# A change to a kernel

A Trainium2 kernel in raw Bass for eight cores. Each change is traced through the code before it is run; then its result is given, and at the end why.

## The inputs

From the reference program:

~~~python
kernel_name = 'mk_seq_preln_d1_jaxref_2048_332231'
def setup_inputs(seed: int = 0):
    np.random.seed(seed)
    _w = jnp.asarray
    def _L0_attn_setup():
        import jax, jax.numpy as jnp
        import numpy as np
        B, S, QD = (2, 4096, 2048)
        H, D = (32, 64)
        INNER = H * D
        key = jax.random.key(seed)
        ks = jax.random.split(key, 6)
        scale = 1.0 / np.sqrt(QD)
        return {'hidden_states': jax.random.normal(ks[0], (B, S, QD), dtype=jnp.float32), 'Wq': jax.random.normal(ks[1], (QD, INNER), dtype=jnp.float32) * scale, 'Wk': jax.random.normal(ks[2], (QD, INNER), dtype=jnp.float32) * scale, 'Wv': jax.random.normal(ks[3], (QD, INNER), dtype=jnp.float32) * scale, 'Wo': jax.random.normal(ks[4], (INNER, QD), dtype=jnp.float32) * (1.0 / np.sqrt(INNER)), 'bo': jax.random.normal(ks[5], (QD,), dtype=jnp.float32) * 0.01}
    _L0_attn_in = _L0_attn_setup()
    def _L0_ffn_setup():
        import jax, jax.numpy as jnp
        import numpy as np
        E, TOP_K, D, H = (8, 2, 2048, 1408)
        B, S = (2, 2048)
        key = jax.random.key(seed)
        ks = jax.random.split(key, 8)
        x = jax.random.normal(ks[0], (B, S, D), dtype=jnp.float32)
        gate_w = jax.random.normal(ks[1], (E, D), dtype=jnp.float32) * (1.0 / np.sqrt(D))
        gate_b = jax.random.normal(ks[2], (E,), dtype=jnp.float32) * 0.01
        bias = jnp.zeros((E,), dtype=jnp.float32)
        w1 = jax.random.normal(ks[3], (E, H, D), dtype=jnp.float32) * (1.0 / np.sqrt(D))
        b1 = jax.random.normal(ks[4], (E, H), dtype=jnp.float32) * 0.01
        w2 = jax.random.normal(ks[5], (E, D, H), dtype=jnp.float32) * (1.0 / np.sqrt(H))
        b2 = jax.random.normal(ks[6], (E, D), dtype=jnp.float32) * 0.01
        return {'x': x, 'gate_w': gate_w, 'gate_b': gate_b, 'bias': bias, 'w1': w1, 'b1': b1, 'w2': w2, 'b2': b2}
    _L0_ffn_in = _L0_ffn_setup()
    _d = {
        "L0_attn_hidden_states": _L0_attn_in["hidden_states"],
        "L0_attn_Wq": _L0_attn_in["Wq"],
        "L0_attn_Wk": _L0_attn_in["Wk"],
        "L0_attn_Wv": _L0_attn_in["Wv"],
        "L0_attn_Wo": _L0_attn_in["Wo"],
        "L0_attn_bo": _L0_attn_in["bo"],
        "L0_ffn_gate_w": _L0_ffn_in["gate_w"],
        "L0_ffn_gate_b": _L0_ffn_in["gate_b"],
        "L0_ffn_bias": _L0_ffn_in["bias"],
        "L0_ffn_w1": _L0_ffn_in["w1"],
        "L0_ffn_b1": _L0_ffn_in["b1"],
        "L0_ffn_w2": _L0_ffn_in["w2"],
        "L0_ffn_b2": _L0_ffn_in["b2"],
    }
    _x0 = _d["L0_attn_hidden_states"]
    _d["L0_attn_hidden_states"] = jax.random.normal(jax.random.fold_in(jax.random.key(seed), 1), (1, 8192, 2048), dtype=_x0.dtype)
    del _x0
    return _d
~~~

## The kernel

This version passes the check below. Parts that the changes do not touch are left out, as marked.

~~~python
import contextlib
import numpy as np
import ml_dtypes
import concourse.bass as bass
import concourse.mybir as mybir
from concourse.bass_utils import run_bass_kernel_spmd
F32 = mybir.dt.float32
BF16 = mybir.dt.bfloat16
I32 = mybir.dt.int32
U32 = mybir.dt.uint32
AF = mybir.ActivationFunctionType
ALU = mybir.AluOpType
AX = mybir.AxisListType
NCORES = 8
TOK = 1024
NTT = TOK // 128
D = 2048
NDT = D // 128
NPAIR = 16
FF = 1408
NHT = 11
NE = 8
KV_TOK = 8192
NKT = KV_TOK // 128
NG = NKT // 4
NB = 2 * NTT + NE - 1
EPS = 1e-5
FC = [(0, 512), (512, 1024), (1024, 1408)]
HG = [(0, 4), (4, 8), (8, 11)]
FAR = 1000000.0
def build_nc():
    nc = bass.Bass("TRN2", target_bir_lowering=False,
                   dynamic_dma_scratch_size=16384)
    def din(name, shape, dt=F32):
        return nc.dram_tensor(name, shape, dt, kind="ExternalInput").ap()
    def dtmp(name, shape, dt=BF16):
        return nc.dram_tensor(name, shape, dt, kind="Internal").ap()
    xr = din("xr", [TOK, D])
    xt = din("xt", [NKT, 128, D])
# ... lines 40 to 53 left out
    out = nc.dram_tensor("out", [TOK, D], F32, kind="ExternalOutput").ap()
# ... lines 55 to 60 left out
    xct = dtmp("xct", [NTT, 128, D])
    xn2 = dtmp("xn2", [TOK, D])
    RW = nc.alloc_sbuf_tensor("RW", [128, 65536], BF16)
    RX = nc.alloc_sbuf_tensor("RX", [128, 16384], BF16)
    RM = nc.alloc_sbuf_tensor("RM", [128, 10272], F32)
    RB = nc.alloc_sbuf_tensor("RB", [128, 1024], F32)
    cb = nc.alloc_sbuf_tensor("cb", [128, 512], BF16)
    cf = nc.alloc_sbuf_tensor("cf", [128, 162], F32)
    gw = nc.alloc_sbuf_tensor("gw", [128, NDT * NE], BF16)
    std = nc.alloc_sbuf_tensor("std", [128, NKT], F32)
    mv = nc.alloc_sbuf_tensor("mv", [128, 2], F32)
    rstd = nc.alloc_sbuf_tensor("rstd", [128, NKT], F32)
    st = nc.alloc_sbuf_tensor("st", [128, 24], F32)
    ve = nc.alloc_sbuf_tensor("ve", [128, 8], F32)
    sd = nc.alloc_sbuf_tensor("sd", [128, 8], F32)
    gbb = nc.alloc_sbuf_tensor("gbb", [128, 16], F32)
    PS = nc.alloc_psum_tensor("PS", [128, 4096], F32)
    def bank(b, n=512):
        return PS[:, 512 * b:512 * b + n]
    def bank16(b):
        return PS[:].bitcast(BF16)[:, 1024 * b:1024 * b + 1024]
# ... lines 82 to 84 left out
    ones = cb[:, 384:512]
# ... lines 86 to 89 left out
    eps_c = cf[:, 146:147]
    teps_c = cf[:, 147:148]
    rm16 = RM[:].bitcast(BF16)
    def wspace(s, n=8192):
        return RW[:, 8192 * s:8192 * s + n]
    def xc_slot(n):
        return RX[:, 2048 * (n % 8):2048 * (n % 8) + 2048]
    def xt_slot(n):
        return RM[:, 2048 * (n % 2):2048 * (n % 2) + 2048]
    def mean_bc(n):
        return RM[:, 4096 + 128 * (n % 2):4096 + 128 * (n % 2) + 128]
    xsum = RM[:, 4352:4480]
    qsum = RM[:, 4480:4608]
    def xpart(k):
        return rm16[:, 9216 + 128 * k:9216 + 128 * k + 128]
    def qpart(k):
        return rm16[:, 9600 + 128 * k:9600 + 128 * k + 128]
    def k_slot(q, t):
        o = 12288 + 512 * (4 * (q % 2) + t)
        return rm16[:, o:o + 512]
    def v_slot(q, t):
        o = 12288 + 4096 + 520 * (4 * (q % 2) + t)
        return rm16[:, o:o + 520]
    v_all = rm16[:, 16384:16384 + 4160]
    thr = RB[:, 0:1024]
    def xcT(dt, c):
        return RW[:, 0:16384].rearrange("p (t k) -> p t k", t=NTT)[
            :, 4 * c:4 * c + 4, 128 * dt:128 * dt + 128]
    def wq_pair(p):
        return RW[:, 16384 + 2048 * p:16384 + 2048 * p + 2048]
    def wo_pair(p):
        o = 49152 + 2048 * p if p < 8 else 16384 + 2048 * (p - 8)
        return RW[:, o:o + 2048]
    def attnT(p):
        return RX[:, 1024 * p:1024 * p + 1024]
    def x1_tile(t):
        if t < 2:
            return RM[:, 2048 * t:2048 * t + 2048]
        rwf = RW[:].bitcast(F32)
        if t < 6:
            return rwf[:, 2048 * (t - 2):2048 * (t - 2) + 2048]
        return rwf[:, 16384 + 2048 * (t - 6):16384 + 2048 * (t - 6) + 2048]
# ... lines 132 to 134 left out
    def qT(p):
        return rm16[:, 16384 + 1024 * (p % 2):16384 + 1024 * (p % 2) + 1024]
    dn = RM[:, 9216:10240]
    def xn2_t(t):
        return rm16[:, 12288 + 2048 * (t % 2):12288 + 2048 * (t % 2) + 2048]
    def xn2T_t(t):
        return rm16[:, 16384 + 2048 * (t % 2):16384 + 2048 * (t % 2) + 2048]
# ... lines 142 to 179 left out
    def xg(b):
        return RX[:, 6144 + 2048 * (b % 2):6144 + 2048 * (b % 2) + 2048]
    def xTb(b):
        return RX[:, 10240 + 2048 * (b % 2):10240 + 2048 * (b % 2) + 2048]
    def ybuf(b):
        return RM[:, 2048 * (b % 2):2048 * (b % 2) + 2048]
    def b1_bc(b):
        o = 8192 if b % 2 == 0 else 17920
        return rm16[:, o:o + FF]
# ... lines 189 to 193 left out
    def sem(name):
        return ctx.enter_context(nc.semaphore(name))
    const_in = sem("const_in")
    gw_in = sem("gw_in")
    bb_cast = sem("bb_cast")
    w_in = [sem("w_in%d" % c) for c in range(8)]
    wq_cast = sem("wq_cast")
    wo_cast = sem("wo_cast")
    we_cast = sem("we_cast")
    xt_in = [sem("xt_in%d" % i) for i in range(2)]
    xct_out = sem("xct_out")
    xct_in = sem("xct_in")
    wq_in = [sem("wq_in%d" % i) for i in range(4)]
    wo_in = [sem("wo_in%d" % i) for i in range(4)]
# ... lines 208 to 220 left out
    act_self = sem("act_self")
    vones = sem("vones")
    xpart_rdy = sem("xpart_rdy")
    qpart_rdy = sem("qpart_rdy")
    sum_mm = sem("sum_mm")
    sub_done = sem("sub_done")
    xc_rdy = sem("xc_rdy")
    sq_done = sem("sq_done")
    sq_red = sem("sq_red")
    rstd_rdy = sem("rstd_rdy")
    proj_mm = sem("proj_mm")
    bank_evac = sem("bank_evac")
    kv_mm = sem("kv_mm")
    kvl_rdy = sem("kvl_rdy")
# ... lines 235 to 270 left out
    yt_done = sem("yt_done")
    y_rdy = sem("y_rdy")
    NI = NG * 32
    sums_before = [(0, None), (1, 0)]
    sums_after = {0: (2, 1), 1: (3, 2), 2: (None, 3),
                  5: (4, None), 11: (5, 4), 18: (6, 5), 24: (7, 6)}
    for g in range(1, NG):
        for j in range(4):
            n = 4 * (g + 1) + j
            if n <= NKT:
                sums_after[32 * g + 8 * j] = (n if n < NKT else None, n - 1)
    sums_at = sorted(sums_after)
    def turn(i):
        return i + len(sums_before) + sum(1 for k in sums_at if k < i)
    mean_use, std_use = {}, {}
    for k, (m, v) in enumerate(sums_before):
        mean_use[m], std_use[v] = k + 1, k + 1
    for i in sums_at:
        m, v = sums_after[i]
        mean_use[m], std_use[v] = turn(i) + 2, turn(i) + 2
    def sync_program(E):
        E.dma_start(out=cb[:], in_=cbf).then_inc(const_in, 16)
        E.dma_start(out=cf[:], in_=cf32).then_inc(const_in, 16)
        E.dma_start(out=gbb[:, 0:NE], in_=gate_b.to_broadcast([128, NE])).then_inc(const_in, 16)
        E.dma_start(out=gbb[:, NE:2 * NE], in_=bias_e.to_broadcast([128, NE])).then_inc(const_in, 16)
        for n in range(NKT):
            if n >= 2:
                if n - 2 < NTT:
                    E.wait_ge(xc_rdy, 2 * (n - 2) + 2)
                    E.dma_start(out=xct[n - 2], in_=xc_slot(n - 2)).then_inc(xct_out, 16)
                E.wait_ge(sq_red, n - 1)
            E.dma_start(out=xt_slot(n), in_=xt[n]).then_inc(xt_in[n % 2], 16)
        last = 32 * (NG - 1)
        E.wait_ge(xct_out, 16 * NTT)
        E.wait_ge(proj_mm, last + 8)
        E.dma_start(out=RW[:, 0:16384].rearrange("p (t k) -> p t k", t=NTT),
                    in_=xct.rearrange("t p k -> p t k")).then_inc(xct_in, 16)
        E.wait_ge(wq_cast, 16 * 4)
        for s in range(4):
            E.wait_ge(proj_mm, last + 4 * (s + 3))
            E.dma_start(out=wspace(2 + s).rearrange("p (a k) -> p a k", a=4),
                        in_=wqb[4 * s:4 * s + 4].rearrange("a p k -> p a k")
                        ).then_inc(wq_in[s], 16)
        E.wait_ge(wo_cast, 16 * 4)
        E.wait_ge(proj_mm, NI)
        for s in range(2):
            E.dma_start(out=wspace(6 + s).rearrange("p (a k) -> p a k", a=4),
                        in_=wob[512 * s:512 * s + 512, :].rearrange("(a p) k -> p a k", p=128)
                        ).then_inc(wo_in[s], 16)
        E.wait_ge(sq_red, NKT)
        E.wait_ge(rstd_rdy, NKT)
        E.dma_start(out=bo_bc, in_=bo.to_broadcast([128, D])).then_inc(bo_in, 16)
        for t in range(2):
            E.dma_start(out=x1_tile(t), in_=xr[128 * t:128 * t + 128, :]).then_inc(x1_in[t], 16)
# ... lines 325 to 333 left out
        E.dma_start(out=w1p[2], in_=w1b[2][0:128, :]).then_inc(we_first[2], 16)
        for t in range(NTT - 1):
            E.wait_ge(ln2_nat, t + 1)
            E.dma_start(out=xn2[128 * t:128 * t + 128, :], in_=xn2_t(t)).then_inc(xn2_out[t % 2], 16)
            E.dma_start(out=out[128 * t:128 * t + 128, :], in_=x1_tile(t)).then_inc(out_head if t < 2 else out_init, 16)
        E.wait_ge(wo_mm, 4 * NTT)
        E.dma_start(out=w1p[0], in_=w1b[0][0:128, :]).then_inc(we_first[0], 16)
        t = NTT - 1
        E.wait_ge(ln2_nat, t + 1)
        E.dma_start(out=xn2[128 * t:128 * t + 128, :], in_=xn2_t(t)).then_inc(xn2_out[t % 2], 16)
        E.dma_start(out=w1p[1], in_=w1b[1][0:128, :]).then_inc(we_first[1], 16)
        E.wait_ge(bb_cast, 32)
        E.wait_ge(xb_rdy, NTT)
        E.dma_start(out=b1_bc(0), in_=b1b[0:1, :].to_broadcast([128, FF])).then_inc(b_first, 16)
        E.dma_start(out=b2_bc, in_=b2b[0:1, :].to_broadcast([128, D])).then_inc(b_first, 16)
        for i in range(3):
            E.dma_start(out=w2p[i], in_=w2b[i][0:128, :]).then_inc(we_first[3 + i], 16)
        E.dma_start(out=out[128 * t:128 * t + 128, :], in_=x1_tile(t)).then_inc(out_init, 16)
# ... lines 352 to 354 left out
    def gpsimd_program(E):
        last_tok = E.to_reg(TOK - 1)
        last_row = E.to_reg(NE * 128 - 1)
        last_exp = E.to_reg(NE - 1)
        E.memset(v_all, 1.0).then_inc(vones, 1)
        for c in range(8):
            w = wk if c % 2 == 0 else wv
            E.dma_start(out=wspace(c), in_=w[c // 2]).then_inc(w_in[c], 16)
        E.dma_start(out=gw[:], in_=gwt).then_inc(gw_in, 16)
        E.dma_start(out=b1b, in_=b1).then_inc(bb_cast, 16)
        E.dma_start(out=b2b, in_=b2).then_inc(bb_cast, 16)
        m = 0
        def pace():
            E.wait_ge(proj_mm, 32 + (15 * m) // 2)
        for s in range(4):
            pace()
            E.dma_start(out=wqb[4 * s:4 * s + 4].rearrange("a p k -> (a p) k"),
                        in_=wq[4 * s:4 * s + 4].rearrange("a p k -> (a p) k")).then_inc(wq_cast, 16)
            m += 1
        for s in range(4):
            pace()
            E.dma_start(out=wob[512 * s:512 * s + 512, :],
                        in_=wo[512 * s:512 * s + 512, :]).then_inc(wo_cast, 16)
            m += 1
        for e in range(NE):
            for c in range(3):
                pace()
                E.dma_start(out=w1b[c][128 * e:128 * e + 128, :], in_=w1[c][e]).then_inc(we_cast, 16)
                m += 1
            for g in range(3):
                pace()
                E.dma_start(out=w2b[g][128 * e:128 * e + 128, :], in_=w2[g][e]).then_inc(we_cast, 16)
                m += 1
        E.wait_ge(bo_in, 16)
        for t in range(NTT):
            E.wait_ge(x1_in[t], 16)
            E.tensor_tensor(x1_tile(t), x1_tile(t), bo_bc, ALU.add).then_inc(xb_rdy, 1)
        E.wait_ge(wo_mm, 4 * NTT)
        E.memset(RX[:, 6144:10240], 0.0).then_inc(xg_zero, 1)
# ... lines 394 to 397 left out
        def gather(b):
            E.indirect_dma_start(
                out=xg(b), out_offset=None, in_=xn2,
                in_offset=bass.IndirectOffsetOnAxis(ap=idx[:, b:b + 1], axis=0),
                bounds_check=last_tok, oob_is_err=False).then_inc(xg_in[b % 2], 16)
        def load(dst, table, ix, b, bound, s):
            E.indirect_dma_start(
                out=dst, out_offset=None, in_=table,
                in_offset=bass.IndirectOffsetOnAxis(ap=ix[:, b:b + 1], axis=0),
                bounds_check=bound, oob_is_err=False).then_inc(s, 16)
        gather(0)
        gather(1)
        E.wait_ge(widx_rdy, 1)
        for b in range(NB):
# ... lines 412 to 433 left out
            E.indirect_dma_start(
                out=out, out_offset=bass.IndirectOffsetOnAxis(ap=idx[:, b:b + 1], axis=0),
                in_=ybuf(b), in_offset=None, bounds_check=last_tok, oob_is_err=False,
                compute_op=ALU.add).then_inc(y_out, 16)
    def vector_program(E):
        done = [0]
        def step(ins):
            ins.then_inc(dve_self, 1)
            done[0] += 1
            E.wait_ge(dve_self, done[0])
        def in_parts(total, part, rdy):
            step(E.tensor_copy(part(0), total))
            step(E.tensor_sub(total, total, part(0)))
            step(E.tensor_copy(part(1), total))
            step(E.tensor_sub(total, total, part(1)))
            E.tensor_copy(part(2), total).then_inc(rdy, 1)
        def sum_x(n):
            E.wait_ge(xt_in[n % 2], 16 * (n // 2 + 1))
            step(E.reduce_sum(xsum, xt_slot(n).rearrange("p (dt k) -> p k dt", dt=NDT), axis=AX.X))
            in_parts(xsum, xpart, xpart_rdy)
        E.wait_ge(const_in, 16 * 4)
        step(E.tensor_add(gbb[:, 0:NE], gbb[:, 0:NE], gbb[:, NE:2 * NE]))
        sum_x(0)
        for n in range(NKT):
            if n >= 1:
                E.wait_ge(bank_evac, std_use[n - 1])
                E.reciprocal(rstd[:, n - 1:n], std[:, n - 1:n]).then_inc(rstd_rdy, 1)
            E.wait_ge(bank_evac, mean_use[n])
            xv = xt_slot(n).rearrange("p (dt k) -> p dt k", dt=NDT)
            E.tensor_tensor(xv, xv, mean_bc(n).unsqueeze(1).to_broadcast([128, NDT, 128]),
                            ALU.subtract).then_inc(sub_done, 1)
            if n + 1 < NKT:
                sum_x(n + 1)
            E.wait_ge(sq_done, 2 * n + 2)
            ins = E.reduce_sum(qsum, xt_slot(n).rearrange("p (dt k) -> p k dt", dt=NDT), axis=AX.X)
            ins.then_inc(sq_red, 1)
            E.wait_ge(sq_red, n + 1)
            in_parts(qsum, qpart, qpart_rdy)
        E.wait_ge(bank_evac, std_use[NKT - 1])
        E.reciprocal(rstd[:, NKT - 1:NKT], std[:, NKT - 1:NKT]).then_inc(rstd_rdy, 1)
        E.wait_ge(kv_mm, 4 * NG)
        for bk in range(6):
            np_ = 3 if bk < 5 else 1
            acc = bank(bk)[:, 0:129 * np_].rearrange("p (a k) -> p a k", k=129)
            mb = bmask.unsqueeze(1).to_broadcast([128, np_, 128])
            E.tensor_tensor(
                kvl[:, 384 * bk:384 * bk + 128 * np_].rearrange("p (a k) -> p a k", k=128),
# ... lines 481 to 485 left out
        for p in range(NPAIR):
            E.wait_ge(att_mm, p + 1)
            E.tensor_tensor(dn, PS[:, 2048:3072], thr, ALU.max).then_inc(den_rdy, 1)
            E.wait_ge(den_inv, p + 1)
            E.tensor_mul(attnT(p), PS[:, 1024:2048], dn).then_inc(att_mul, 1)
        def res_chunk(t, c):
            bk = ((6, 7, 0, 1) if t % 2 == 0 else (2, 3, 4, 5))[c]
            xs = x1_tile(t)[:, 512 * c:512 * c + 512]
            if c == 0:
                E.wait_ge(xb_rdy, t + 1)
            E.wait_ge(wo_mm, 4 * t + c + 1)
            E.tensor_tensor(xs, bank(bk), xs, ALU.add).then_inc(res_add, 1)
            E.wait_ge(res_add, 4 * t + c + 1)
            ins = E.bn_stats(st[:, 6 * c:6 * c + 6], xs)
            if c == 3:
                step(ins)
        def ln2(t):
            step(E.bn_aggr(mv[:, 0:2], st[:, 0:24]))
            E.tensor_scalar_add(ve[:, 4:5], mv[:, 1:2], EPS).then_inc(ln2_ve, 1)
            E.wait_ge(ln2_sd, t + 1)
            if t >= 1:
                E.wait_ge(ln2_nat, t)
            step(E.reciprocal(ve[:, 6:7], sd[:, 4:5]))
            E.scalar_tensor_tensor(ve[:, 7:8], mv[:, 0:1], -1.0, ve[:, 6:7],
                                   ALU.mult, ALU.mult).then_inc(ln2_ab, 1)
        def t2_evac(t):
            a0 = 6 if t % 2 == 0 else 2
            E.wait_ge(t2_mm, 2 * t + 1)
            if t >= 2:
                E.wait_ge(gate_mm, t - 1)
            E.tensor_copy(xn2T_t(t)[:, 0:1024], bank16(a0)).then_inc(t2_dve, 1)
        def choose(t):
            a2 = 0 if t % 2 == 0 else 4
            E.wait_ge(gate_mm, t + 1)
            E.tensor_tensor(scb, bank(a2, NE), gbb[:, 0:NE], ALU.add).then_inc(gate_rd, 1)
            E.wait_ge(gate_rd, t + 1)
            step(E.max(mx, scb))
# ... lines 523 to 528 left out
            E.tensor_tensor(mk[:, 8 * t:8 * t + 8], oh1[:, 8 * t:8 * t + 8],
                            oh2[:, 8 * t:8 * t + 8], ALU.add).then_inc(mk_rdy, 1)
        for t in range(NTT):
            for c in range(4):
# ... lines 533 to 550 left out
        E.tensor_tensor(pos8.rearrange("p (t e) -> p t e", e=NE),
                        bank(0, 64).rearrange("p (t e) -> p t e", e=NE),
                        bslot.unsqueeze(1).to_broadcast([128, NTT, NE]), ALU.add).then_inc(rank_rd, 1)
        E.wait_ge(rank_rd, 1)
        for k, oh in ((0, oh1), (1, oh2)):
# ... lines 556 to 603 left out
        def xT_out(b):
            for h in range(2):
                E.wait_ge(xT_mm, 2 * b + h + 1)
                if b >= 2:
                    E.wait_ge(w1_mm, 3 * (b - 1))
                E.tensor_copy(xTb(b)[:, 1024 * h:1024 * h + 1024], bank16(h)).then_inc(xT_evac, 1)
        xT_out(0)
        for b in range(NB):
            def bias(c):
                a, z = FC[c]
                if c == 0 and b == 0:
                    E.wait_ge(b_first, 32)
                elif c == 0:
                    E.wait_ge(b1_in[b % 2], 16 * ((b + 1) // 2))
                E.wait_ge(w1_mm, 3 * b + c + 1)
                if b >= 1:
                    E.wait_ge(silu_done, 3 * (b - 1) + c + 1)
                E.tensor_tensor(zb[:, a:z], bank(c, z - a), b1_bc(b)[:, a:z],
                                ALU.add).then_inc(zb_done, 1)
            def hT_out(c):
                a, z = FC[c]
                E.wait_ge(hT_mm, 3 * b + c + 1)
                if b >= 1 and c == 0:
                    E.wait_ge(w2_mm, 3 * b)
                o = 512 * (c % 2)
                E.tensor_copy(hT[:, a:z], bank16(3)[:, o:o + z - a]).then_inc(hT_evac, 1)
# ... lines 630 to 644 left out
            for c in range(4):
                E.tensor_tensor(ybuf(b)[:, 512 * c:512 * c + 512], bank(4 + c),
                                b2_bc[:, 512 * c:512 * c + 512], ALU.add).then_inc(yt_done, 1)
    def scalar_program(E):
        done = [0]
        def step(ins):
            ins.then_inc(act_self, 1)
            done[0] += 1
            E.wait_ge(act_self, done[0])
        uses = [0]
        def sums_out(m, v):
            bk = 6 + uses[0] % 2
            uses[0] += 1
            E.wait_ge(sum_mm, sums[0] + 1)
            sums[0] += 1
            if m is not None:
                ins = E.activation(mean_bc(m), bank(bk, 128), AF.Copy, scale=1.0 / D)
            if v is not None:
                ins = E.activation(std[:, v:v + 1], bank(bk)[:, 128:129], AF.Sqrt, bias=eps_c,
                                   scale=1.0 / D)
                if v < NTT:
                    ins = E.activation(thr[:, 128 * v:128 * v + 128], bank(bk)[:, 256:384],
                                       AF.Sqrt, bias=teps_c, scale=1e-12 / D)
            ins.then_inc(bank_evac, 1)
        def centred(n, h):
            if h == 0:
                E.wait_ge(sub_done, n + 1)
                if n == NTT:
                    E.wait_ge(xct_out, 16 * NTT)
            E.copy(xc_slot(n)[:, 1024 * h:1024 * h + 1024],
                   xt_slot(n)[:, 1024 * h:1024 * h + 1024]).then_inc(xc_rdy, 1)
        def squared(n, h):
            E.wait_ge(xc_rdy, 2 * n + 2)
            sl = xt_slot(n)[:, 1024 * h:1024 * h + 1024]
            E.activation(sl, sl, AF.Square).then_inc(sq_done, 1)
        E.wait_ge(const_in, 16 * 4)
        E.wait_ge(vones, 1)
        sums = [0]
        for m, v in sums_before:
            sums_out(m, v)
            for h in range(2):
                centred(m, h)
            for h in range(2):
                squared(m, h)
        for i in range(NI):
            g, c, t = i // 32, (i // 4) % 8, i % 4
            n = 4 * g + t
            q = 4 * g + c // 2
            bk = 6 + uses[0] % 2
            uses[0] += 1
            if c == 0:
                E.wait_ge(rstd_rdy, n + 1)
            E.wait_ge(proj_mm, i + 1)
            if q >= 2:
                E.wait_ge(kv_mm, q - 1)
            if c % 2 == 0:
                E.activation(k_slot(q, t), bank(bk), AF.Relu,
                             scale=rstd[:, n:n + 1]).then_inc(bank_evac, 1)
            else:
                E.activation(v_slot(q, t).rearrange("p (a k) -> p a k", k=130)[:, :, 0:128],
                             bank(bk).rearrange("p (a k) -> p a k", k=128), AF.Identity,
                             scale=rstd[:, n:n + 1]).then_inc(bank_evac, 1)
            if i in sums_after:
                m, v = sums_after[i]
                sums_out(m, v)
                if m is not None and i < 4:
                    for h in range(2):
                        centred(m, h)
                    for h in range(2):
                        squared(m, h)
            for d, part in ((2, centred), (3, centred), (4, squared), (5, squared)):
                m = sums_after[i - d][0] if i - d >= 4 and i - d in sums_after else None
                if m is not None:
                    part(m, d % 2)
        def q_out(p):
            o = 3072 if p % 2 == 0 else 0
            E.wait_ge(q_mm, p + 1)
            if p >= 2:
                E.wait_ge(att_mm, p - 1)
            E.activation(qT(p), PS[:, o:o + 1024], AF.Relu).then_inc(q_evac, 1)
        def invert(p):
            E.wait_ge(den_rdy, p + 1)
            step(E.activation(dn, dn, AF.Ln))
            E.activation(dn, dn, AF.Exp, scale=-1.0).then_inc(den_inv, 1)
        E.wait_ge(kv_mm, 4 * NG)
        q_out(0)
        for p in range(1, NPAIR):
# ... lines 732 to 734 left out
        def ln2(t):
            E.wait_ge(ln2_ve, t + 1)
            E.activation(sd[:, 4:5], ve[:, 4:5], AF.Sqrt).then_inc(ln2_sd, 1)
            E.wait_ge(ln2_ab, t + 1)
            if t >= 2:
                E.wait_ge(xn2_out[t % 2], 16 * (t // 2))
                E.wait_ge(t2_mm, 2 * (t - 1))
            E.activation(xn2_t(t), x1_tile(t), AF.Identity, bias=ve[:, 7:8],
                         scale=ve[:, 6:7]).then_inc(ln2_nat, 1)
        def t2_evac(t):
            a1 = 7 if t % 2 == 0 else 3
            E.wait_ge(t2_mm, 2 * t + 2)
            if t >= 2:
                E.wait_ge(gate_mm, t - 1)
            E.copy(xn2T_t(t)[:, 1024:2048], bank16(a1)).then_inc(t2_act, 1)
# ... lines 750 to 756 left out
        for b in range(NB):
# ... lines 758 to 762 left out
            E.wait_ge(yt_done, 4 * b + 4)
            E.activation(ybuf(b), ybuf(b), AF.Copy, scale=gslot[:, b:b + 1]).then_inc(y_rdy, 1)
    def tensor_program(E):
        E.wait_ge(const_in, 16 * 4)
        pend = [None]
        def kv_products(q):
            j = q % 4
            E.wait_ge(bank_evac, turn(8 * q + 7) + 1)
            for t in range(4):
                for a in range(4):
                    p = 4 * j + a
                    o = 512 * (p // 3) + 129 * (p % 3)
                    ins = E.matmul(PS[:, o:o + 129], k_slot(q, t)[:, 128 * a:128 * a + 128],
                                   v_slot(q, t)[:, 130 * a:130 * a + 129],
                                   start=(q < 4 and t == 0 and p % 3 == 0),
                                   stop=(q >= 4 * NG - 4 and t == 3), skip_group_check=True)
            ins.then_inc(kv_mm, 1)
        uses = [0]
        def sums(m, v):
            bk = 6 + uses[0] % 2
            if uses[0] >= 2:
                E.wait_ge(bank_evac, uses[0] - 1)
            uses[0] += 1
            if m is not None:
                E.wait_ge(xpart_rdy, m + 1)
                for k in range(3):
                    ins = E.matmul(bank(bk, 128), ones, xpart(k), start=(k == 0), stop=(k == 2),
                                   skip_group_check=True)
            if v is not None:
                E.wait_ge(qpart_rdy, v + 1)
                for k in range(3):
                    ins = E.matmul(bank(bk)[:, 128:129], qpart(k), ones[:, 0:1],
                                   start=(m is None and k == 0), stop=(k == 2),
                                   skip_group_check=True)
                if v < NTT:
                    for k in range(3):
                        ins = E.matmul(bank(bk)[:, 256:384], ones, qpart(k), start=False,
                                       stop=(k == 2), skip_group_check=True)
            ins.then_inc(sum_mm, 1)
        for m, v in sums_before:
            sums(m, v)
        for i in range(NI):
            g, c, t = i // 32, (i // 4) % 8, i % 4
            n = 4 * g + t
            if c == 0:
                E.wait_ge(xc_rdy, 2 * n + 2)
            if g == 0 and t == 0:
                E.wait_ge(w_in[c], 16)
            bk = 6 + uses[0] % 2
            if uses[0] >= 2:
                E.wait_ge(bank_evac, uses[0] - 1)
            uses[0] += 1
            for dt in range(NDT):
                ins = E.matmul(bank(bk), xc_slot(n)[:, 128 * dt:128 * dt + 128],
                               wspace(c)[:, 512 * dt:512 * dt + 512],
                               start=(dt == 0), stop=(dt == NDT - 1))
            ins.then_inc(proj_mm, 1)
            if c % 2 == 0 and t == 0 and i > 0:
                kv_products(i // 8 - 1)
            if i in sums_after:
                m, v = sums_after[i]
                sums(m, v)
        kv_products(4 * NG - 1)
        def q_proj(p):
            o = 6 if p % 2 == 0 else 0
            if p == 0:
                E.wait_ge(bank_evac, turn(NI))
                E.wait_ge(xct_in, 16)
            if p == 1:
# ... lines 832 to 860 left out
        def out_proj(t, c):
# ... lines 862 to 864 left out
            if t >= 2:
                E.wait_ge(res_add, 4 * (t - 2) + c + 1)
                if c < 2:
                    E.wait_ge(t2_dve if c == 0 else t2_act, t - 1)
                if c == 2:
                    E.wait_ge(gate_rd, t - 1)
# ... lines 871 to 879 left out
        def transpose2(t):
            a0 = 6 if t % 2 == 0 else 2
            E.wait_ge(ln2_nat, t + 1)
            E.wait_ge(res_add, 4 * t + 2)
            for h in range(2):
                for u in range(8):
                    d0 = 1024 * h + 128 * u
                    ins = E.transpose(bank16(a0 + h)[:, 128 * u:128 * u + 128],
                                      xn2_t(t)[:, d0:d0 + 128], ident)
                ins.then_inc(t2_mm, 1)
        def gate(t):
            a2 = 0 if t % 2 == 0 else 4
            E.wait_ge(t2_dve, t + 1)
            E.wait_ge(t2_act, t + 1)
            E.wait_ge(res_add, 4 * t + 3)
            if t == 0:
                E.wait_ge(gw_in, 16)
            for dt in range(NDT):
                ins = E.matmul(bank(a2, NE), xn2T_t(t)[:, 128 * dt:128 * dt + 128],
                               gw[:, 8 * dt:8 * dt + 8], start=(dt == 0), stop=(dt == NDT - 1))
            ins.then_inc(gate_mm, 1)
# ... lines 901 to 911 left out
        E.matmul(bank(0, 64), ltri, mk, start=True, stop=False, skip_group_check=True)
# ... lines 913 to 953 left out
            def h_turn(c):
                a, z = FC[c]
                E.wait_ge(silu_done, 3 * b + c + 1)
                if b >= 1 or c >= 1:
                    E.wait_ge(hT_evac, 3 * b + c)
                o = 512 * (c % 2)
                for u in range((z - a) // 128):
                    ins = E.transpose(bank16(3)[:, o + 128 * u:o + 128 * u + 128],
                                      hrow[:, a + 128 * u:a + 128 * u + 128], ident)
                ins.then_inc(hT_mm, 1)
# ... lines 964 to 992 left out
        def _(E):
            sync_program(E)
        @block.gpsimd
        def _(E):
            gpsimd_program(E)
        @block.vector
        def _(E):
            vector_program(E)
        @block.scalar
        def _(E):
            scalar_program(E)
        @block.tensor
        def _(E):
            tensor_program(E)
    return nc
_NC_CACHE = []
# ... lines 1009 to 1011 left out
    def f32(a):
        return np.asarray(a, dtype=np.float32)
    def flat(a):
        return np.ascontiguousarray(a)
    x = f32(L0_attn_hidden_states).reshape(KV_TOK, D)
    def by_chunk(w):
        return flat(w.reshape(NDT, 128, 4, 512).transpose(2, 1, 0, 3).reshape(4, 128, NDT * 512))
# ... lines 1019 to 1064 left out
~~~

## The check

Each version is built for the chip and then run in the instruction-level simulator with its race detector on. The run must end, and the outputs must be finite and agree with the reference within bounds. A version can fail by a data race, a semaphore race, a deadlock, NaN or inf, wrong values, a read of memory that it has not written, or a refusal by the build. The simulator fills memory that was never written with NaN and refuses most reads of bytes that still belong to an earlier tile. The race detector takes semaphore waits and drains, with what follows from them, as order. Queue order serves between TensorE's matmuls and transposes, except in the row-tile case below; on another engine it does not order a compute instruction's write after an earlier compute instruction's read, whatever the distance. It also counts as data races, when nothing orders them, two engines on one PSUM bank and 32-partition quadrant, reads included; two matmuls from different row tiles of one tiling mode into one bank and quadrant; and two Pool instructions in which different Q7 cores both read or both write the same 16 partitions, the cores being counted from each operand's start partition. A wait on an engine's compute instruction covers its earlier compute instructions. Most reads of SBUF or PSUM bytes last written under another tensor's name are refused, padding included.

## Change 1, to the kernel above

~~~diff
--- before.py
+++ after.py
@@ -95,15 +95,20 @@
     def xc_slot(n):
         return RX[:, 2048 * (n % 8):2048 * (n % 8) + 2048]
     def xt_slot(n):
+        if 2 <= n < 6:
+            return RW[:].bitcast(F32)[:, 24576 + 2048 * (n - 2):24576 + 2048 * (n - 2) + 2048]
         return RM[:, 2048 * (n % 2):2048 * (n % 2) + 2048]
     def mean_bc(n):
         return RM[:, 4096 + 128 * (n % 2):4096 + 128 * (n % 2) + 128]
     xsum = RM[:, 4352:4480]
     qsum = RM[:, 4480:4608]
-    def xpart(k):
-        return rm16[:, 9216 + 128 * k:9216 + 128 * k + 128]
-    def qpart(k):
-        return rm16[:, 9600 + 128 * k:9600 + 128 * k + 128]
+    xhalf = RM[:, 5376:5888]
+    def xpart(n, k):
+        o = 9216 + 384 * (n % 2) + 128 * k
+        return rm16[:, o:o + 128]
+    def qpart(n, k):
+        o = 9984 + 384 * (n % 2) + 128 * k
+        return rm16[:, o:o + 128]
     def k_slot(q, t):
         o = 12288 + 512 * (4 * (q % 2) + t)
         return rm16[:, o:o + 512]
@@ -201,6 +206,7 @@
     wo_cast = sem("wo_cast")
     we_cast = sem("we_cast")
     xt_in = [sem("xt_in%d" % i) for i in range(2)]
+    xt_first = [sem("xt_first%d" % i) for i in range(4)]
     xct_out = sem("xct_out")
     xct_in = sem("xct_in")
     wq_in = [sem("wq_in%d" % i) for i in range(4)]
@@ -222,7 +228,11 @@
     vones = sem("vones")
     xpart_rdy = sem("xpart_rdy")
     qpart_rdy = sem("qpart_rdy")
-    sum_mm = sem("sum_mm")
+    mean_mm = sem("mean_mm")
+    dev_mm = sem("dev_mm")
+    mean_rdy = sem("mean_rdy")
+    std_rdy = sem("std_rdy")
+    pool_self = sem("pool_self")
     sub_done = sem("sub_done")
     xc_rdy = sem("xc_rdy")
     sq_done = sem("sq_done")
@@ -271,35 +281,66 @@
     yt_done = sem("yt_done")
     y_rdy = sem("y_rdy")
     NI = NG * 32
-    sums_before = [(0, None), (1, 0)]
-    sums_after = {0: (2, 1), 1: (3, 2), 2: (None, 3),
-                  5: (4, None), 11: (5, 4), 18: (6, 5), 24: (7, 6)}
-    for g in range(1, NG):
+    FIRST = 8
+    PASSES = []
+    for j in range(4):
+        if j == 0:
+            PASSES += [(0, 0, 0), (0, 4, 1), (1, 0, 0), (1, 4, 1)]
+        else:
+            PASSES += [(2 * j, 0, 2 * j), (2 * j + 1, 0, 2 * j),
+                       (2 * j, 4, 2 * j + 1), (2 * j + 1, 4, 2 * j + 1)]
+    for g in range(2, NG):
+        PASSES += [(c, 4 * g, 4 * g + c // 2) for c in range(8)]
+    def place_of(i):
+        c, n0, q = PASSES[i // 4]
+        return c, n0 + i % 4, q
+    v_end = {}
+    for k, (c, n0, q) in enumerate(PASSES):
+        if c % 2 == 1:
+            v_end[q] = 4 * k + 3
+    sums_after = {48: (8, None), 50: (9, None), 58: (None, 8), 60: (10, 9), 63: (11, 10),
+                  66: (None, 11), 70: (12, None), 76: (13, 12), 82: (14, 13), 88: (15, 14)}
+    for g in range(3, NG):
         for j in range(4):
             n = 4 * (g + 1) + j
             if n <= NKT:
                 sums_after[32 * g + 8 * j] = (n if n < NKT else None, n - 1)
     sums_at = sorted(sums_after)
     def turn(i):
-        return i + len(sums_before) + sum(1 for k in sums_at if k < i)
+        return i + sum(1 for k in sums_at if k < i)
     mean_use, std_use = {}, {}
-    for k, (m, v) in enumerate(sums_before):
-        mean_use[m], std_use[v] = k + 1, k + 1
+    centred_at, squared_at = {}, {}
     for i in sums_at:
         m, v = sums_after[i]
         mean_use[m], std_use[v] = turn(i) + 2, turn(i) + 2
+        if m is not None:
+            at = {8: (52, 53, 54, 55), 9: (54, 55, 56, 57), 10: (61, 61, 62, 62),
+                  11: (64, 64, 65, 65)}.get(m, (i + 2, i + 3, i + 4, i + 5))
+            for h in range(2):
+                centred_at.setdefault(at[h], []).append((m, h))
+                squared_at.setdefault(at[2 + h], []).append((m, h))
+    def xt_wait(E, n):
+        if 2 <= n < 6:
+            E.wait_ge(xt_first[n - 2], 16)
+        else:
+            E.wait_ge(xt_in[n % 2], 16 if n < 2 else 16 * (n // 2 - 1))
     def sync_program(E):
         E.dma_start(out=cb[:], in_=cbf).then_inc(const_in, 16)
         E.dma_start(out=cf[:], in_=cf32).then_inc(const_in, 16)
         E.dma_start(out=gbb[:, 0:NE], in_=gate_b.to_broadcast([128, NE])).then_inc(const_in, 16)
         E.dma_start(out=gbb[:, NE:2 * NE], in_=bias_e.to_broadcast([128, NE])).then_inc(const_in, 16)
-        for n in range(NKT):
-            if n >= 2:
-                if n - 2 < NTT:
-                    E.wait_ge(xc_rdy, 2 * (n - 2) + 2)
-                    E.dma_start(out=xct[n - 2], in_=xc_slot(n - 2)).then_inc(xct_out, 16)
-                E.wait_ge(sq_red, n - 1)
+        for n in range(2):
             E.dma_start(out=xt_slot(n), in_=xt[n]).then_inc(xt_in[n % 2], 16)
+        E.wait_ge(w_in[0], 16)
+        for n in range(2, 6):
+            E.dma_start(out=xt_slot(n), in_=xt[n]).then_inc(xt_first[n - 2], 16)
+        for n in range(6, NKT):
+            E.wait_ge(sq_red, n - 5 if n < 8 else n - 1)
+            E.dma_start(out=xt_slot(n), in_=xt[n]).then_inc(xt_in[n % 2], 16)
+            if n == FIRST + 1:
+                for k in range(NTT):
+                    E.wait_ge(xc_rdy, 2 * k + 2)
+                    E.dma_start(out=xct[k], in_=xc_slot(k)).then_inc(xct_out, 16)
         last = 32 * (NG - 1)
         E.wait_ge(xct_out, 16 * NTT)
         E.wait_ge(proj_mm, last + 8)
@@ -356,35 +397,60 @@
         last_tok = E.to_reg(TOK - 1)
         last_row = E.to_reg(NE * 128 - 1)
         last_exp = E.to_reg(NE - 1)
-        E.memset(v_all, 1.0).then_inc(vones, 1)
-        for c in range(8):
+        done = [0]
+        def step(ins):
+            ins.then_inc(pool_self, 1)
+            done[0] += 1
+            E.wait_ge(pool_self, done[0])
+        def load_chunk(c):
             w = wk if c % 2 == 0 else wv
             E.dma_start(out=wspace(c), in_=w[c // 2]).then_inc(w_in[c], 16)
+        def sum_squares(n):
+            E.wait_ge(sq_done, 2 * n + 2)
+            sq = xt_slot(n)
+            for k in (1024, 512, 256):
+                step(E.tensor_tensor(sq[:, 0:k], sq[:, 0:k], sq[:, k:2 * k], ALU.add))
+            E.tensor_tensor(qsum, sq[:, 0:128], sq[:, 128:256], ALU.add).then_inc(sq_red, 1)
+            E.wait_ge(sq_red, n + 1)
+            if n >= 2:
+                E.wait_ge(dev_mm, n - 1)
+            step(E.tensor_copy(qpart(n, 0), qsum))
+            step(E.tensor_tensor(qsum, qsum, qpart(n, 0), ALU.subtract))
+            step(E.tensor_copy(qpart(n, 1), qsum))
+            step(E.tensor_tensor(qsum, qsum, qpart(n, 1), ALU.subtract))
+            E.tensor_copy(qpart(n, 2), qsum).then_inc(qpart_rdy, 1)
+            E.wait_ge(qpart_rdy, n + 1)
+        load_chunk(0)
+        E.memset(v_all, 1.0).then_inc(vones, 1)
+        sum_squares(0)
+        for n in range(1, FIRST):
+            sum_squares(n)
+            if n >= 6:
+                E.wait_ge(sq_red, 4 if n == 6 else 6)
+            load_chunk(n)
         E.dma_start(out=gw[:], in_=gwt).then_inc(gw_in, 16)
         E.dma_start(out=b1b, in_=b1).then_inc(bb_cast, 16)
         E.dma_start(out=b2b, in_=b2).then_inc(bb_cast, 16)
-        m = 0
-        def pace():
-            E.wait_ge(proj_mm, 32 + (15 * m) // 2)
+        n = FIRST
         for s in range(4):
-            pace()
+            sum_squares(n)
+            n += 1
             E.dma_start(out=wqb[4 * s:4 * s + 4].rearrange("a p k -> (a p) k"),
                         in_=wq[4 * s:4 * s + 4].rearrange("a p k -> (a p) k")).then_inc(wq_cast, 16)
-            m += 1
         for s in range(4):
-            pace()
+            sum_squares(n)
+            n += 1
             E.dma_start(out=wob[512 * s:512 * s + 512, :],
                         in_=wo[512 * s:512 * s + 512, :]).then_inc(wo_cast, 16)
-            m += 1
         for e in range(NE):
             for c in range(3):
-                pace()
+                sum_squares(n)
+                n += 1
                 E.dma_start(out=w1b[c][128 * e:128 * e + 128, :], in_=w1[c][e]).then_inc(we_cast, 16)
-                m += 1
             for g in range(3):
-                pace()
+                sum_squares(n)
+                n += 1
                 E.dma_start(out=w2b[g][128 * e:128 * e + 128, :], in_=w2[g][e]).then_inc(we_cast, 16)
-                m += 1
         E.wait_ge(bo_in, 16)
         for t in range(NTT):
             E.wait_ge(x1_in[t], 16)
@@ -441,36 +507,52 @@
             ins.then_inc(dve_self, 1)
             done[0] += 1
             E.wait_ge(dve_self, done[0])
-        def in_parts(total, part, rdy):
-            step(E.tensor_copy(part(0), total))
-            step(E.tensor_sub(total, total, part(0)))
-            step(E.tensor_copy(part(1), total))
-            step(E.tensor_sub(total, total, part(1)))
-            E.tensor_copy(part(2), total).then_inc(rdy, 1)
         def sum_x(n):
-            E.wait_ge(xt_in[n % 2], 16 * (n // 2 + 1))
-            step(E.reduce_sum(xsum, xt_slot(n).rearrange("p (dt k) -> p k dt", dt=NDT), axis=AX.X))
-            in_parts(xsum, xpart, xpart_rdy)
+            xt_wait(E, n)
+            x4 = xt_slot(n)
+            step(E.tensor_tensor(xhalf, x4[:, 0:512], x4[:, 512:1024], ALU.add))
+            step(E.tensor_tensor(xhalf, xhalf, x4[:, 1024:1536], ALU.add))
+            step(E.tensor_tensor(xhalf, xhalf, x4[:, 1536:2048], ALU.add))
+            step(E.tensor_tensor(xhalf[:, 0:256], xhalf[:, 0:256], xhalf[:, 256:512], ALU.add))
+            step(E.tensor_tensor(xsum, xhalf[:, 0:128], xhalf[:, 128:256], ALU.add))
+            step(E.tensor_copy(xpart(n, 0), xsum))
+            step(E.tensor_sub(xsum, xsum, xpart(n, 0)))
+            step(E.tensor_copy(xpart(n, 1), xsum))
+            step(E.tensor_sub(xsum, xsum, xpart(n, 1)))
+            E.tensor_copy(xpart(n, 2), xsum).then_inc(xpart_rdy, 1)
+            E.wait_ge(xpart_rdy, n + 1)
+        def subtract(n):
+            xv = xt_slot(n).rearrange("p (dt k) -> p dt k", dt=NDT)
+            E.tensor_tensor(xv, xv, mean_bc(n).unsqueeze(1).to_broadcast([128, NDT, 128]),
+                            ALU.subtract).then_inc(sub_done, 1)
+        def invert_std(n):
+            E.reciprocal(rstd[:, n:n + 1], std[:, n:n + 1]).then_inc(rstd_rdy, 1)
         E.wait_ge(const_in, 16 * 4)
         step(E.tensor_add(gbb[:, 0:NE], gbb[:, 0:NE], gbb[:, NE:2 * NE]))
         sum_x(0)
-        for n in range(NKT):
-            if n >= 1:
-                E.wait_ge(bank_evac, std_use[n - 1])
-                E.reciprocal(rstd[:, n - 1:n], std[:, n - 1:n]).then_inc(rstd_rdy, 1)
-            E.wait_ge(bank_evac, mean_use[n])
-            xv = xt_slot(n).rearrange("p (dt k) -> p dt k", dt=NDT)
-            E.tensor_tensor(xv, xv, mean_bc(n).unsqueeze(1).to_broadcast([128, NDT, 128]),
-                            ALU.subtract).then_inc(sub_done, 1)
-            if n + 1 < NKT:
-                sum_x(n + 1)
-            E.wait_ge(sq_done, 2 * n + 2)
-            ins = E.reduce_sum(qsum, xt_slot(n).rearrange("p (dt k) -> p k dt", dt=NDT), axis=AX.X)
-            ins.then_inc(sq_red, 1)
-            E.wait_ge(sq_red, n + 1)
-            in_parts(qsum, qpart, qpart_rdy)
-        E.wait_ge(bank_evac, std_use[NKT - 1])
-        E.reciprocal(rstd[:, NKT - 1:NKT], std[:, NKT - 1:NKT]).then_inc(rstd_rdy, 1)
+        sum_x(1)
+        for n in range(FIRST):
+            E.wait_ge(mean_rdy, n + 1)
+            subtract(n)
+            if n >= 2:
+                E.wait_ge(std_rdy, n - 1)
+                invert_std(n - 2)
+            if n + 2 < FIRST:
+                sum_x(n + 2)
+        for n in range(FIRST - 2, FIRST):
+            E.wait_ge(std_rdy, n + 1)
+            invert_std(n)
+        sum_x(FIRST)
+        for i in sums_at:
+            m, v = sums_after[i]
+            if v is not None:
+                E.wait_ge(bank_evac, std_use[v])
+                invert_std(v)
+            if m is not None:
+                E.wait_ge(bank_evac, mean_use[m])
+                subtract(m)
+                if m + 1 < NKT:
+                    sum_x(m + 1)
         E.wait_ge(kv_mm, 4 * NG)
         for bk in range(6):
             np_ = 3 if bk < 5 else 1
@@ -652,19 +734,28 @@
             done[0] += 1
             E.wait_ge(act_self, done[0])
         uses = [0]
+        def mean_out(n):
+            E.wait_ge(mean_mm, n + 1)
+            if n >= 2:
+                E.wait_ge(sub_done, n - 1)
+            E.activation(mean_bc(n), bank(n % 3, 128), AF.Copy, scale=1.0 / D).then_inc(mean_rdy, 1)
+        def dev_out(n):
+            E.wait_ge(dev_mm, n + 1)
+            bk = 3 + n % 3
+            E.activation(std[:, n:n + 1], bank(bk, 1), AF.Sqrt, bias=eps_c, scale=1.0 / D)
+            E.activation(thr[:, 128 * n:128 * n + 128], bank(bk)[:, 128:256], AF.Sqrt,
+                         bias=teps_c, scale=1e-12 / D).then_inc(std_rdy, 1)
         def sums_out(m, v):
             bk = 6 + uses[0] % 2
             uses[0] += 1
-            E.wait_ge(sum_mm, sums[0] + 1)
-            sums[0] += 1
+            if v is not None:
+                E.wait_ge(dev_mm, v + 1)
             if m is not None:
+                E.wait_ge(mean_mm, m + 1)
                 ins = E.activation(mean_bc(m), bank(bk, 128), AF.Copy, scale=1.0 / D)
             if v is not None:
                 ins = E.activation(std[:, v:v + 1], bank(bk)[:, 128:129], AF.Sqrt, bias=eps_c,
                                    scale=1.0 / D)
-                if v < NTT:
-                    ins = E.activation(thr[:, 128 * v:128 * v + 128], bank(bk)[:, 256:384],
-                                       AF.Sqrt, bias=teps_c, scale=1e-12 / D)
             ins.then_inc(bank_evac, 1)
         def centred(n, h):
             if h == 0:
@@ -679,17 +770,8 @@
             E.activation(sl, sl, AF.Square).then_inc(sq_done, 1)
         E.wait_ge(const_in, 16 * 4)
         E.wait_ge(vones, 1)
-        sums = [0]
-        for m, v in sums_before:
-            sums_out(m, v)
-            for h in range(2):
-                centred(m, h)
-            for h in range(2):
-                squared(m, h)
-        for i in range(NI):
-            g, c, t = i // 32, (i // 4) % 8, i % 4
-            n = 4 * g + t
-            q = 4 * g + c // 2
+        def project_out(i):
+            c, n, q = place_of(i)
             bk = 6 + uses[0] % 2
             uses[0] += 1
             if c == 0:
@@ -698,24 +780,35 @@
             if q >= 2:
                 E.wait_ge(kv_mm, q - 1)
             if c % 2 == 0:
-                E.activation(k_slot(q, t), bank(bk), AF.Relu,
+                E.activation(k_slot(q, n % 4), bank(bk), AF.Relu,
                              scale=rstd[:, n:n + 1]).then_inc(bank_evac, 1)
             else:
-                E.activation(v_slot(q, t).rearrange("p (a k) -> p a k", k=130)[:, :, 0:128],
+                E.activation(v_slot(q, n % 4).rearrange("p (a k) -> p a k", k=130)[:, :, 0:128],
                              bank(bk).rearrange("p (a k) -> p a k", k=128), AF.Identity,
                              scale=rstd[:, n:n + 1]).then_inc(bank_evac, 1)
+        mean_out(0)
+        mean_out(1)
+        for n in range(FIRST):
+            for h in range(2):
+                centred(n, h)
+            for h in range(2):
+                squared(n, h)
+            if n >= 1:
+                dev_out(n - 1)
+                project_out(n - 1)
+            if n + 2 < FIRST:
+                mean_out(n + 2)
+        dev_out(FIRST - 1)
+        project_out(FIRST - 1)
+        for i in range(FIRST, NI):
+            project_out(i)
             if i in sums_after:
                 m, v = sums_after[i]
                 sums_out(m, v)
-                if m is not None and i < 4:
-                    for h in range(2):
-                        centred(m, h)
-                    for h in range(2):
-                        squared(m, h)
-            for d, part in ((2, centred), (3, centred), (4, squared), (5, squared)):
-                m = sums_after[i - d][0] if i - d >= 4 and i - d in sums_after else None
-                if m is not None:
-                    part(m, d % 2)
+            for m, h in centred_at.get(i, ()):
+                centred(m, h)
+            for m, h in squared_at.get(i, ()):
+                squared(m, h)
         def q_out(p):
             o = 3072 if p % 2 == 0 else 0
             E.wait_ge(q_mm, p + 1)
@@ -766,47 +859,66 @@
         E.wait_ge(const_in, 16 * 4)
         pend = [None]
         def kv_products(q):
-            j = q % 4
-            E.wait_ge(bank_evac, turn(8 * q + 7) + 1)
+            j = q // 2 if q < 8 else q % 4
+            if q == 0:
+                E.wait_ge(mean_rdy, FIRST)
+                E.wait_ge(std_rdy, FIRST)
+            E.wait_ge(bank_evac, turn(v_end[q]) + 1)
             for t in range(4):
                 for a in range(4):
                     p = 4 * j + a
                     o = 512 * (p // 3) + 129 * (p % 3)
                     ins = E.matmul(PS[:, o:o + 129], k_slot(q, t)[:, 128 * a:128 * a + 128],
                                    v_slot(q, t)[:, 130 * a:130 * a + 129],
-                                   start=(q < 4 and t == 0 and p % 3 == 0),
+                                   start=(q < 8 and q % 2 == 0 and t == 0 and p % 3 == 0),
                                    stop=(q >= 4 * NG - 4 and t == 3), skip_group_check=True)
             ins.then_inc(kv_mm, 1)
         uses = [0]
+        def mean_first(n):
+            E.wait_ge(xpart_rdy, n + 1)
+            if n >= 3:
+                E.wait_ge(mean_rdy, n - 2)
+            for k in range(3):
+                ins = E.matmul(bank(n % 3, 128), ones, xpart(n, k), start=(k == 0), stop=(k == 2))
+            ins.then_inc(mean_mm, 1)
+        def dev_first(n):
+            E.wait_ge(qpart_rdy, n + 1)
+            if n >= 3:
+                E.wait_ge(std_rdy, n - 2)
+            bk = 3 + n % 3
+            for k in range(3):
+                E.matmul(bank(bk, 1), qpart(n, k), ones[:, 0:1], start=(k == 0), stop=(k == 2),
+                         skip_group_check=True)
+            for k in range(3):
+                ins = E.matmul(bank(bk)[:, 128:256], ones, qpart(n, k), start=False, stop=(k == 2),
+                               skip_group_check=True)
+            ins.then_inc(dev_mm, 1)
         def sums(m, v):
             bk = 6 + uses[0] % 2
-            if uses[0] >= 2:
-                E.wait_ge(bank_evac, uses[0] - 1)
+            E.wait_ge(bank_evac, uses[0] - 1)
             uses[0] += 1
             if m is not None:
                 E.wait_ge(xpart_rdy, m + 1)
                 for k in range(3):
-                    ins = E.matmul(bank(bk, 128), ones, xpart(k), start=(k == 0), stop=(k == 2),
+                    ins = E.matmul(bank(bk, 128), ones, xpart(m, k), start=(k == 0), stop=(k == 2),
                                    skip_group_check=True)
+                ins.then_inc(mean_mm, 1)
             if v is not None:
                 E.wait_ge(qpart_rdy, v + 1)
                 for k in range(3):
-                    ins = E.matmul(bank(bk)[:, 128:129], qpart(k), ones[:, 0:1],
+                    ins = E.matmul(bank(bk)[:, 128:129], qpart(v, k), ones[:, 0:1],
                                    start=(m is None and k == 0), stop=(k == 2),
                                    skip_group_check=True)
-                if v < NTT:
-                    for k in range(3):
-                        ins = E.matmul(bank(bk)[:, 256:384], ones, qpart(k), start=False,
-                                       stop=(k == 2), skip_group_check=True)
-            ins.then_inc(sum_mm, 1)
-        for m, v in sums_before:
-            sums(m, v)
+                ins.then_inc(dev_mm, 1)
+        mean_first(0)
+        mean_first(1)
         for i in range(NI):
-            g, c, t = i // 32, (i // 4) % 8, i % 4
-            n = 4 * g + t
+            c, n, q = place_of(i)
+            if 2 <= i < FIRST + 2:
+                dev_first(i - 2)
             if c == 0:
                 E.wait_ge(xc_rdy, 2 * n + 2)
-            if g == 0 and t == 0:
+            if i < 64 and n == 0:
                 E.wait_ge(w_in[c], 16)
             bk = 6 + uses[0] % 2
             if uses[0] >= 2:
@@ -817,8 +929,10 @@
                                wspace(c)[:, 512 * dt:512 * dt + 512],
                                start=(dt == 0), stop=(dt == NDT - 1))
             ins.then_inc(proj_mm, 1)
-            if c % 2 == 0 and t == 0 and i > 0:
-                kv_products(i // 8 - 1)
+            if i + 2 < FIRST:
+                mean_first(i + 2)
+            if i % 4 == 0 and i > 0 and PASSES[i // 4 - 1][0] % 2 == 1:
+                kv_products(PASSES[i // 4 - 1][2])
             if i in sums_after:
                 m, v = sums_after[i]
                 sums(m, v)
~~~

### Trace

1. Hunks in order.
- `xt_slot`: n = 2..5 move to RW as F32 columns 24576 + 2048(n-2), 32 KiB in all. `xhalf` is RM 5376:5888. `xpart` and `qpart` get two parities in rm16 9216..10751.
- Semaphores: `xt_first[4]`, `mean_mm`, `dev_mm`, `mean_rdy`, `std_rdy` and `pool_self` arrive; `sum_mm` goes.
- Schedule: `PASSES`, `place_of`, `v_end`, a new `sums_after`, `turn`, `centred_at`, `squared_at`, `xt_wait`.
- Sync: the loads of xt and the stores of xct are reordered.
- Pool: `sum_squares` replaces Vector's reduction and `pace`; the w chunks are interleaved.
- Vector: `sum_x` becomes a tree; `subtract` and `invert_std` are split out.
- Scalar: `mean_out`, `dev_out` (banks 0-2 and 3-5), `project_out`.
- Tensor: `mean_first`, `dev_first`, a changed `kv_products` order and start.

2. Space. F32 columns 24576..32767 are BF16 49152..65535, which are `wspace(6)` and `wspace(7)`. Tiles 2,3 lie in wspace 6 and tiles 4,5 in wspace 7. RM: `xhalf` F32 5376:5888 is rm16 10752:11776; the parts end at 9984+768 = 10752; `k_slot` starts at 12288. qsum is rm16 8960:9216. Nothing overlaps.

3. Are chunks 6 and 7 loaded over live tiles? Pool runs `sum_squares(n)`, then for n = 6 waits `sq_red` 4 and loads chunk 6. sq_red 4 follows square sums 0..3, Pool's last reads of tiles 2 and 3. Vector's `subtract` and Scalar's copies and squares precede sq_done, which Pool awaited. For n = 7, sq_red 6 covers tiles 4,5. It closes.

4. Loads of xt. n = 6 waits sq_red 1 (tile 0's slot) and n = 7 waits 2. n = 8 waits 7, tile 6's sum. `xt_in[0]` counts: n=0 gives 16, n=6 gives 32 = 16*(3-1), n=8 gives 48 = 16*3. Each load follows the previous user of its slot, so increments do not mix. Pool's tree writes sq in place before the qsum write, with a step after each level, so sq_red covers the final reads.

5. xct stores. After n = 9 is issued, the loop waits xc_rdy up to 16 and stores tiles 0..7. Load 9 waits sq_red 8, which needs xc_rdy 16. `centred(8,0)` waits xct_out 128, guarding xc slot 0 against the store's read; slot 0's matmul readers are step 9.

6. Startup chain. Pool loads chunk 0 and writes `v_all`, then waits sq_done 2. Vector: sum_x(0), sum_x(1). PE: mean_first(0), mean_first(1). Scalar: mean_out(0), mean_out(1). Vector subtracts 0; sum_x(2) needs xt_first[0], after w_in[0]. Scalar centres and squares tile 0, then dev_out(0) waits dev_mm 1. PE at i = 0 waits xc_rdy 2 and w_in[0], projects, runs mean_first(2); i = 1 needs xc_rdy 4, yet Scalar is at dev_out only after `centred(1)`: for n = 1 it centres and squares 1 and then calls dev_out(0). PE i = 1 proceeds, mean_first(3), then i = 2 dev_first(0). Scalar dev_out(0) passes, then project_out(0) waits rstd_rdy 1: Vector at n = 2 waits mean_rdy 3 before invert_std(0).

7. Is that a cycle? Scalar's order is centred 0, squared 0, mean_out(2), centred 1, squared 1, dev_out(0), project_out(0), mean_out(3). mean_out(2) comes at n = 0 and waits mean_mm 3 (PE, i = 0) and sub_done 1. So mean_rdy 3 is set before dev_out(0). Vector at n = 2 subtracts, waits std_rdy 1, inverts 0. project_out(0) passes. PE at i = 2 after dev_first(0) waits xc_rdy 6: Scalar's centred(2) after mean_out(3), which needs mean_mm 4 (PE, i = 1). Then the bank wait: uses = 2 needs bank_evac 1, from project_out(0). The pattern holds. dev_first(1) at i = 3 needs qpart_rdy 2 on Pool: sum_squares(1) precedes load 1, so no wait on it. Pool's sum_squares(2) waits dev_mm 1, made at PE i = 2.

8. Tail of the first tiles. i = 8 is pass (1,0,0), c = 1, n = 0? PASSES: (0,0,0), (0,4,1), (1,0,0), so i = 0..7 are c = 0, n = 0..7. i = 8: dev_first(6), w_in[1], fine. i = 9: dev_first(7). Scalar's dev_out(7) precedes project_out(7). Needs dev_mm 8 at PE i = 9; i = 8 needs bank_evac 7 (project_out(6)), i = 9 needs bank_evac 8, checked after dev_first(7). dev_first is before the bank wait, and project_out(6) comes at n = 7 before dev_out(7). No cycle. project_out(7) needs rstd_rdy 8; Vector inverts 7 after std_rdy 8. It passes.

9. xc slot reuse. Readers of tiles 0..3 are PASSES with n0 = 0. In j = 3: passes 12 to 15 are (6,0,6), (7,0,6), (6,4,7), (7,4,7), i = 48..63. Tile 0's last is i = 52, tile 1's 53, 2's 54, 3's 55. `centred(8,·)` after project_out(52), which waited proj_mm 53: tile 0 is done. `centred(9)` at 54: tile 1 is 53, done. Tile 10 at 61, 11 at 64 likewise. Tile 12 (i+2 = 72) over slot 4: last read i = 60. Tile 16 comes at 96+2 = 98 over slot 0; tile 8's last is i = 64+28 = 92. Fine.

10. xc readiness. PE i = 64 needs xc_rdy 18, i = 67 needs tile 11: xc_rdy 24. centred(11) at Scalar i = 64, needing proj_mm 65; PE runs 65, 66. i = 66 needs bank_evac 64 + sums. Sums before 66: 48, 50, 58, 60, 63 give 5. Scalar past 64 does centred(11) then square, needing sub_done 12, from sums at 63. Fine. rstd(8) for project_out(64): v 8 at i = 58, Vector inverts. v 9 at 60: qpart_rdy 10, needing squared(9) at Scalar 56,57. v 10 at 63: squared(10) at 62. PE at 63's sums waits qpart_rdy 11; Scalar's 62 needs proj_mm 63, done. v 11 at 66: squared(11) at 65; project_out(67) needs it, and sums(66) precedes 67. Good.

11. Pool order against xt. sum_squares(8) at Pool comes after load_chunk(7), independent. m 9 at i = 50: sum_x(9) needs xt 9, gated by sq_red 8. m 10 at 60: xt 10 needs sq_red 9 (squared(8) at Scalar 54,55). Vector after i = 50: subtract(9) then sum_x(10), waits, then i = 58 invert 8. sum_x(10) needs only sq_red 9. m 11: xt 11 needs sq_red 10, squared(9) at 57. Then m 12 at 70: sq_red 11. Fine. Counted `sq_done` order: squared follows n order.

12. mean_bc reuse. mean_out(n≥2) waits sub_done n-1. In sums_out(8), mean_bc(8) overwrites tile 6's, read by subtract(6). The block has no sub_done wait, but Scalar earlier passed centred(7), waiting sub_done 8. For 9: subtract(7), same. m = 10 at 60 follows centred(8), sub_done 9. m = 11 at 63: overwrites 9's; centred(9) at 54 precedes. Closed. xpart parity: sum_x(n+2) rewrites parts read by mean matmul n; it follows subtract(n), behind mean_rdy n+1. sum_x(8) follows mean_rdy 8. In the loop sum_x(m+1) rewrites parts of m-1, whose mean was evacuated.

13. qpart reuse waits dev_mm n-1: two tiles back. qsum is rewritten after qpart_rdy n. Pool TensorTensor reads and writes SBUF only; k-wide halves on all 128 partitions, the same core per partition.

14. Banks. kv_products(0) fires at i = 12 (pass 2 has c = 1); PS banks 0..5 were used by the first sums. It waits mean_rdy 8 and std_rdy 8, covering Scalar's reads. Then starts: q even < 8, j = q//2, p = 4j + a, start at p%3 == 0, t == 0. p = 0,3,6,9,12,15 each clear their own bank once, and p = 4,5 overwrite on clear bits. Order q = 0..7 gives j 0,0,1,1, so bank 1 (p = 3,4,5) starts in q = 0. Good. q = 1 comes at i = 16, v_end[1] = 15.

15. k_slot and v_slot. In j ≥ 1, passes are (2j,0,2j), (2j+1,0,2j), ...: sequential. In j = 0, k of q = 0 and q = 1 use both parities. q = 2 at i = 16 waits kv_mm 1, and q = 3 waits 2: kv_products(1) fires in PE i = 16 after its projection. project_out(16) waits kv_mm 1, from i = 12. q = 3 first at i = 24: kv_mm 2 at i = 16. q≥8 follows the same spacing, kv_mm q-1 at 8 per q.

16. turn: bank_evac no longer counts initial sums; the project bank uses start at 0, matching `uses`. kv_products(q) waits turn(v_end)+1, that projection's evacuation. mean_use = turn(i)+2 counts the sum after i. Both sides use `uses` parity. The 7th and 8th waits hold.

17. thr and dev banks: column 0 start clears the bank; columns 128:256 overwrite. Scalar reads one column and 128:256, both written. In sums without v<NTT, v ≥ 8, so thr 0..7 is complete.

18. Casting DMAs lost `pace`. Pool's n runs 8..63: 4+4+48 = 56 = NKT - 8. Targets wqb, wob, w1b, w2b are DRAM temporaries; consumers wait on wq_cast, wo_cast and we_cast. Do the removed waits order anything else? v_all's memset precedes vones; wspace loads touch fresh RW apart from step 3. Sync's later `E.wait_ge(sq_red, NKT)` and `rstd_rdy` now leave x1 tiles 0,1 in RM 0:4096 against Pool's reads, covered by sq_red 64. bo_bc's place is left out; if it overlaps qpart or qsum, Pool's last split after sq_red 64 might collide: dev_mm 64 precedes rstd_rdy 64, so Pool's split is done.

19. Precision: xsum and qsum are F32 with three BF16 parts, and the same summands in another order. qT lies at 16384+ on rm16, unaffected.

20. Forecast. The riskiest new accesses are the RW tiles beneath chunks 6 and 7, closed by `E.wait_ge(sq_red, 4 if n == 6 else 6)`, and the Scalar/PE startup ring, closed by `mean_out(n + 2)` preceding the next `dev_out`. No printed line leaves a fault, so a pass is the likelier result.

Verdict before the run: it passes the check (chance of passing: 77 in 100).

### Result

The version passed the check. It also gave the right result on a Trainium2 chip.

## Why change 1 passed

A near version failed with a data race:

~~~text
PsumBankConflict: PSUM bank conflict (core 0): Activation READ(PS) and the earlier PE WRITE(PS) both use PSUM bank 6, partitions 0-31, and nothing orders them: the earlier instruction is PE instruction #1175 and engine Activation is only synchronized with PE instructions through #1172.
Prior Instruction I-8923 :  PE Matmult out=[dt.float32@PS_set+3200:[[4096, 128], [1, 1]]] in=[dt.bfloat16@cb_set+384:[[512, 128], [1, 1]], dt.bfloat16@RM_set+10624:[[20544, 128], [1, 128]]] start_tensor_calc=False stop_tensor_calc=True tile_size=(128, 128) tile_position=(0, 0)  update:S[dev_mm]++1
[cut]
~~~

From that version to this one:

~~~diff
--- before.py
+++ after.py
@@ -299,6 +299,6 @@
         if c % 2 == 1:
             v_end[q] = 4 * k + 3
-    sums_after = {48: (8, None), 50: (9, None), 58: (None, 8), 60: (10, 9), 64: (11, 10),
-                  67: (None, 11), 70: (12, None), 76: (13, 12), 82: (14, 13), 88: (15, 14)}
+    sums_after = {48: (8, None), 50: (9, None), 58: (None, 8), 60: (10, 9), 63: (11, 10),
+                  66: (None, 11), 70: (12, None), 76: (13, 12), 82: (14, 13), 88: (15, 14)}
     for g in range(3, NG):
         for j in range(4):
@@ -315,6 +315,6 @@
         mean_use[m], std_use[v] = turn(i) + 2, turn(i) + 2
         if m is not None:
-            at = {8: (52, 53, 54, 55), 9: (54, 55, 56, 57), 10: (61, 62, 63, 64),
-                  11: (65, 65, 66, 66)}.get(m, (i + 2, i + 3, i + 4, i + 5))
+            at = {8: (52, 53, 54, 55), 9: (54, 55, 56, 57), 10: (61, 61, 62, 62),
+                  11: (64, 64, 65, 65)}.get(m, (i + 2, i + 3, i + 4, i + 5))
             for h in range(2):
                 centred_at.setdefault(at[h], []).append((m, h))
@@ -749,9 +749,10 @@
             bk = 6 + uses[0] % 2
             uses[0] += 1
+            if v is not None:
+                E.wait_ge(dev_mm, v + 1)
             if m is not None:
                 E.wait_ge(mean_mm, m + 1)
                 ins = E.activation(mean_bc(m), bank(bk, 128), AF.Copy, scale=1.0 / D)
             if v is not None:
-                E.wait_ge(dev_mm, v + 1)
                 ins = E.activation(std[:, v:v + 1], bank(bk)[:, 128:129], AF.Sqrt, bias=eps_c,
                                    scale=1.0 / D)
~~~

The easiest place to break is a joint sum such as `60: (10, 9)`. In the Tensor program, `sums(m, v)` writes the mean into `bank(bk, 128)` and signals `mean_mm`. It then writes three deviation matmuls into column 128 of the same bank and signals `dev_mm`.

The near version let Scalar read the mean after `E.wait_ge(mean_mm, m + 1)` alone, with the `dev_mm` wait only after that read.

The message fits. PS+3200 is bank 6 (3072) plus 128, and RM+10624 is 9984+384+256, the third part of an odd tile. PE #1175 carries `dev_mm`, while Activation is ordered only through #1172. Counting PE matmuls up to i = 60, #1172 is the last mean matmul of that joint sum, which leaves the three deviation matmuls #1173 to #1175 open. Tile 9 at i = 60 fits: 61 projections and three earlier sums make 64 uses, so bank 6.

Here `if v is not None: E.wait_ge(dev_mm, v + 1)` stands before either read, so both groups are complete. The kernel before the change had one `sum_mm` signal after both groups.

The other differing lines do not touch the sum at i = 60 or this race. They undo circular waits that the message does not report: with `64: (11, 10)` Scalar's wait for `dev_mm` 11 stood before `squared(10, 1)`, on which that count depends, and with `67: (None, 11)` `project_out(67)` waited for `rstd_rdy` 12 before the sum that leads to it.

The rule is the checker's: two engines on one bank and quadrant conflict, reads included, disjoint columns no defence. The Trainium skill's PSUM page says trn2 raises `PSUM_COLLISION` for such overlap. The near version's chip behaviour: not run.

The trace in hindsight. The forecast was right, but no step examined the danger that the near version met. Step 16 checked the `bank_evac` counts and that both sides share the `uses` parity, and step 17 the separate banks of the first eight tiles and `thr`. Neither placed the `dev_mm` wait against the mean read in `sums_out`.

Step 10 is false in "i = 66 needs bank_evac 64 + sums", with sums 5: before i = 66 there are 66 projections and 5 sums, so the wait is for 71 - 1 = 70, not 69. The outcome is unchanged, since that count includes `project_out(64)`, which Scalar runs before `centred(11)`.

Step 18 did not know the place of `bo_bc`, but its argument holds wherever in `qpart` or `qsum` that lies: `E.wait_ge(rstd_rdy, NKT)` stands before that load and follows Pool's last split. The pass agrees with that and with the startup ring of steps 6 to 8.

To carry over. When one completion signal after two matmul groups in a PSUM bank is split in two, check that the first read of that bank by another engine waits for the later group, even where it reads only the earlier group's columns.
